# A change to a kernel

A Trainium2 kernel in Tile for eight cores. Each change is traced through the code before it is run; then its result is given, and at the end why.

## The inputs

From the reference program:

~~~python
kernel_name = 'mk_prb_d2_jaxref_r8_00fd4c'
~~~

The reference program's inputs, by name, type and shape, before any split over the cores:

~~~text
L0_attn_query: bfloat16 [2, 512, 256]
L0_attn_w_q: bfloat16 [256, 2048]
L0_attn_b_q: bfloat16 [2048]
L0_attn_w_k: bfloat16 [256, 2048]
L0_attn_b_k: bfloat16 [2048]
L0_attn_w_v: bfloat16 [256, 2048]
L0_attn_b_v: bfloat16 [2048]
L0_attn_w_o: bfloat16 [2048, 256]
L0_attn_b_o: bfloat16 [256]
L0_ffn_sim_matrix: bfloat16 [256, 32]
L0_ffn_gates: bfloat16 [32]
L0_ffn_w_q: bfloat16 [32, 64, 256]
L0_ffn_w_k: bfloat16 [32, 64, 256]
L0_ffn_w_v: bfloat16 [32, 64, 256]
L0_ffn_o_weights: bfloat16 [32, 64, 256]
L1_attn_Wq: bfloat16 [256, 256]
L1_attn_bq: bfloat16 [256]
L1_attn_Wk: bfloat16 [256, 256]
L1_attn_bk: bfloat16 [256]
L1_attn_Wv: bfloat16 [256, 256]
L1_attn_bv: bfloat16 [256]
L1_attn_Wo: bfloat16 [256, 256]
L1_attn_bo: bfloat16 [256]
L1_ffn_gate_weight: bfloat16 [8, 256]
L1_ffn_gate_up_proj: bfloat16 [8, 1024, 256]
L1_ffn_down_proj: bfloat16 [8, 256, 512]
~~~

## The kernel

This version passes the check below. Parts that the changes do not touch are left out, as marked.

~~~python
import math
from contextlib import ExitStack
import ml_dtypes
import numpy as np
import concourse.bass as bass
import concourse.tile as tile
from concourse import mybir
from concourse.libnrt import (
    PhysicalAddress,
    get_dma_mask_from_physical,
    logical_to_physical_core_id,
)
BF = mybir.dt.bfloat16
F32 = mybir.dt.float32
U32 = mybir.dt.uint32
POOL = mybir.EngineType.Pool
ALU = mybir.AluOpType
ACTF = mybir.ActivationFunctionType
AX = mybir.AxisListType
NEG = -1e30
C8 = ("core_a", "core_b", "hbm")
C4 = ("core_b", "hbm")
# ... lines 23 to 35 left out
def _peers(arm):
    base = arm.logical - arm.logical % 8
    res = []
    for r in range(8):
        ph = logical_to_physical_core_id(base + r, arm.node_id_4)
        res.append((PhysicalAddress.from_phys(ph), get_dma_mask_from_physical(arm.pa.phys, ph)))
    return res
def _pick(masks, per):
    taken = 0
    res = [0] * len(masks)
    for k in sorted(range(len(masks)), key=lambda i: bin(masks[i]).count("1")):
        free = [e for e in range(16) if (masks[k] >> e) & 1 and not (taken >> e) & 1][:per]
        assert len(free) == per, (masks, per)
        res[k] = sum(1 << e for e in free)
        taken |= res[k]
    return res
def _consts():
# ... lines 53 to 63 left out
    iota8 = np.tile(np.arange(8, dtype=np.float32)[None, :], (128, 1))
# ... lines 65 to 73 left out
    for _ in range(3):
# ... lines 75 to 92 left out
def kernel(tc, ins, outs):
    nc = tc.nc
    PE, ACT, DVE, GP, SP = nc.tensor, nc.scalar, nc.vector, nc.gpsimd, nc.sync
    ET = mybir.EngineType
    I = ins
# ... lines 98 to 105 left out
    with (
        tc.sbuf_pool(name="sb", bufs=1) as sb,
        tc.sbuf_pool(name="wk", bufs=3) as wk,
        tc.psum_pool(name="psA", bufs=3) as psA,
        tc.psum_pool(name="psB", bufs=2) as psB,
        tc.psum_pool(name="psC", bufs=3) as psC,
        tc.manual_schedule(engines={ET.PE, ET.Activation, ET.DVE, ET.Pool, ET.SP}),
    ):
        def T(shape, dt, name):
            return sb.tile(shape, dt, name=name)
        def two(shape, dt, name):
            return [T(shape, dt, name + "ab"[k]) for k in range(2)]
        recv1 = two([128, 2, 256], BF, "recv1")
        XT = two([128, 8, 2, 64], BF, "XT")
# ... lines 120 to 140 left out
        simb = T([128, 2, 32], BF, "simb")
# ... lines 142 to 147 left out
        fv = T([128, 16, 256], BF, "fv")
        SP.dma_start(out=fv[:], in_=I["L0_ffn_w_v"].rearrange("e (s h) c -> (e s) h c", s=4))
        fo = T([128, 16, 256], BF, "fo")
# ... lines 151 to 176 left out
        qkv = qk_d[:, 0, :].rearrange("p (g n c) -> p g n c", g=4, n=4)
# ... lines 178 to 182 left out
        jdv = DVE.partition_id() % 4
# ... lines 184 to 209 left out
        xnT = T([128, 2, 512], BF, "xnT")
        def ln0_stats(hf):
            for t in (2 * hf, 2 * hf + 1):
                st = wk.tile([128, 6], F32, name="bnst")
                DVE.bn_stats(out=st[:], in_=xt[:, t, :])
                DVE.bn_aggr(out=mv0[:, t, :], in_=st[:])
            ve = T([128, 2], F32, "ve0%d" % hf)
            DVE.tensor_scalar(out=ve[:], in0=mv0[:, 2 * hf:2 * hf + 2, 1], scalar1=1e-5, scalar2=None, op0=ALU.add)
            GP.tensor_tensor(out=rs0[:, 2 * hf:2 * hf + 2], in0=ve[:], in1=mh[:], op=ALU.pow)
        def ln0_norm(hf):
            for t in (2 * hf, 2 * hf + 1):
                DVE.tensor_scalar(out=xnb[:, t, :], in0=xt[:, t, :], scalar1=mv0[:, t, 0:1], scalar2=rs0[:, t:t + 1], op0=ALU.subtract, op1=ALU.mult)
        def ln0_T(hf):
            pt = psB.tile([128, 2, 256], BF, name="tpb", tag="b")
            for a in range(2):
                for t in range(2):
                    PE.transpose(pt[:, a, t * 128:(t + 1) * 128], xnb[:, 2 * hf + t, a * 128:(a + 1) * 128], ident)
            DVE.tensor_copy(out=xnT[:, :, 256 * hf:256 * hf + 256], in_=pt[:])
        bT = T([128, 12], F32, "bT")
        bqs = T([128, 4], F32, "bqs")
        def bias0():
            pb = psC.tile([128, 12], BF, name="pbias", tag="c")
            PE.transpose(pb[:], brow[:], ident[0:12, 0:12])
            DVE.tensor_copy(out=bT[:], in_=pb[:])
            DVE.tensor_scalar(out=bqs[:], in0=bT[:, 0:4], scalar1=SC0, scalar2=None, op0=ALU.mult)
        qT = T([128, 4, 512], BF, "qT")
        kT = T([128, 4, 512], BF, "kT")
        vv = T([128, 4, 4, 129], BF, "vv")
        GP.memset(vv[:, :, :, 128:129], 1.0)
        def qk_proj(h, hf):
            c0 = 256 * hf
            pq = psA.tile([128, 512], F32, name="pq", tag="a")
            for k, nm in enumerate("qk"):
                for a in range(2):
                    PE.matmul(pq[:, 256 * k:256 * k + 256], lhsT=wsb[nm][:, a, h * 128:(h + 1) * 128], rhs=xnT[:, a, c0:c0 + 256], start=a == 0, stop=a == 1)
            ACT.activation(out=qT[:, h, c0:c0 + 256], in_=pq[:, 0:256], func=ACTF.Identity, bias=bqs[:, h:h + 1], scale=SC0)
            ACT.activation(out=kT[:, h, c0:c0 + 256], in_=pq[:, 256:512], func=ACTF.Identity, bias=bT[:, 4 + h:5 + h])
        def v_proj(t):
            pv = psA.tile([128, 512], F32, name="pv", tag="a")
            for a in range(2):
                PE.matmul(pv[:], lhsT=xnT[:, a, t * 128:(t + 1) * 128], rhs=wsb["v"][:, a, :], start=a == 0, stop=a == 1)
            dst, src = vv[:, t, :, 0:128], pv[:].rearrange("p (h d) -> p h d", h=4)
            if t % 2:
                ACT.copy(out=dst, in_=src)
            else:
                DVE.tensor_copy(out=dst, in_=src)
        OT = two([128, 4, 256], BF, "OT")
        class Unit:
            def mx(self):
                self.nm = wk.tile([128, 1], F32, name="nm", bufs=6)
                DVE.tensor_reduce(out=self.nm[:], in_=self.S[:, 0:self.N], axis=AX.X, op=ALU.max, negate=True)
            def e(self):
                N = self.N
                self.P = wk.tile([128, 512], BF, name="P", bufs=5)
                ACT.activation(out=self.P[:, 0:N], in_=self.S[:, 0:N], func=ACTF.Exp, bias=self.nm[:])
            def t1(self):
                N, pp, eng = self.N, self.pp, self.ev
                self.PT = wk.tile([128, 512], BF, name="PT", bufs=4)
                if eng:
                    ACT.copy(out=self.PT[:, 0:N], in_=pp[:, 0:N])
                else:
                    DVE.tensor_copy(out=self.PT[:, 0:N], in_=pp[:, 0:N])
        pos = {}
        class U0(Unit):
            ev = 0
            def __init__(self, h, n):
                self.h, self.n, self.N = h, n, 128 * (n + 1)
            def s(self):
                h, n, N = self.h, self.n, self.N
                self.S = psA.tile([128, 512], F32, name="S", tag="a")
                PE.matmul(self.S[:, 0:N], lhsT=qT[:, h, n * 128:(n + 1) * 128], rhs=kT[:, h, 0:N], start=True, stop=True)
                PE.matmul(self.S[:, N - 128:N], lhsT=ident, rhs=maskd, start=False, stop=True, skip_group_check=True)
            def t0(self):
                pp = psB.tile([128, 512], BF, name="pp", tag="b")
                for kb in range(self.n + 1):
                    PE.transpose(pp[:, kb * 128:(kb + 1) * 128], self.P[:, kb * 128:(kb + 1) * 128], ident)
                self.pp = pp
            def p(self):
                h, n = self.h, self.n
                n2 = n % 2
                if n2 == 0:
                    pos[0] = psC.tile([128, 2, 129], F32, name="po", tag="c")
# ... lines 292 to 294 left out
                if n2:
                    rr = wk.tile([128, 2], F32, name="rr")
                    DVE.reciprocal(out=rr[:], in_=po[:, :, 128])
                    self.O = wk.tile([128, 2, 128], BF, name="On", bufs=3)
                    for k in range(2):
                        ACT.activation(out=self.O[:, k, :], in_=po[:, k, 0:128], func=ACTF.Copy, scale=rr[:, k:k + 1])
            def q(self):
                h, n = self.h, self.n
                if n % 2:
                    pt = psB.tile([128, 2, 128], BF, name="pot", tag="b")
                    for k in range(2):
                        PE.transpose(pt[:, k, :], self.O[:, k, :], ident)
                    dst = OT[n // 2][:, h, :].rearrange("p (j n i) -> p n j i", n=2, j=4)
                    src = pt[:].rearrange("p n (j i) -> p n j i", j=4)
                    if h % 2:
                        ACT.activation(out=dst, in_=src, func=ACTF.Identity, bias=bT[:, 8 + h:9 + h])
                    else:
                        DVE.tensor_scalar(out=dst, in0=src, scalar1=bT[:, 8 + h:9 + h], scalar2=None, op0=ALU.add)
        wvd = T([128, 2, 64], BF, "wvd")
        wodT = T([128, 2, 64], BF, "wodT")
        wod = T([64, 256], BF, "wod")
        cT = T([64, 128], BF, "cT")
        def gating():
            rsp = T([128, 4, 2], BF, "rsp")
            DVE.tensor_copy(out=rsp[:, :, 0], in_=rs0[:])
            DVE.tensor_tensor(out=rsp[:, :, 1], in0=rs0[:], in1=rsp[:, :, 0], op=ALU.subtract)
            mr = T([128, 4], F32, "mr")
            DVE.tensor_tensor(out=mr[:], in0=rs0[:], in1=mv0[:, :, 0], op=ALU.mult)
            mrp = T([128, 4, 2], BF, "mrp")
            DVE.tensor_copy(out=mrp[:, :, 0], in_=mr[:])
            DVE.tensor_tensor(out=mrp[:, :, 1], in0=mr[:], in1=mrp[:, :, 0], op=ALU.subtract)
            ps = psC.tile([128, 3, 2], F32, name="psr", tag="c")
            for a in range(2):
                for t in range(4):
                    PE.matmul(ps[:, a, :], lhsT=xt[:, t, a * 128:(a + 1) * 128], rhs=rsp[:, t, :], start=t == 0, stop=t == 3)
            for t in range(4):
                PE.matmul(ps[:, 2, :], lhsT=onesb[:], rhs=mrp[:, t, :], start=t == 0, stop=t == 3)
            yield
            sm = T([128, 2, 33], F32, "sm")
            simf = T([128, 2, 32], F32, "simf")
            GP.tensor_copy(out=simf[:], in_=simb[:])
            DVE.tensor_tensor(out=sm[:, :, 0:32], in0=simb[:], in1=simb[:], op=ALU.mult)
            s3 = T([128, 3], F32, "s3")
            DVE.tensor_reduce(out=s3[:], in_=ps[:], axis=AX.X, op=ALU.add)
            sr = T([128, 2], F32, "sr")
            DVE.tensor_scalar(out=sr[:], in0=s3[:, 0:2], scalar1=s3[:, 2:3], scalar2=None, op0=ALU.subtract)
            DVE.tensor_tensor(out=sm[:, :, 32], in0=sr[:], in1=sr[:], op=ALU.mult)
            srb = T([128, 2, 128], F32, "srb")
            for a in range(2):
                DVE.tensor_scalar(out=srb[:, a, :], in0=onesf[:], scalar1=sr[:, a:a + 1], scalar2=None, op0=ALU.mult)
            pn = psC.tile([128, 72], F32, name="pn", tag="c")
            for a in range(2):
                PE.matmul(pn[0:33, 64:65], lhsT=sm[:, a, :], rhs=onesf[:, 0:1], start=a == 0, stop=a == 1)
            for a in range(2):
                PE.matmul(pn[:, 0:32], lhsT=srb[:, a, :], rhs=simf[:, a, :], start=a == 0, stop=a == 1)
            yield
            nrm = T([33, 1], F32, "nrm")
# ... lines 352 to 354 left out
            rn = T([33, 1], F32, "rn")
            GP.tensor_tensor(out=rn[:], in0=nrm[:], in1=mh[0:33, 0:1], op=ALU.pow)
            yield
            th = T([128, 32], F32, "th")
            ACT.activation(out=th[:], in_=gatb[:], func=ACTF.Tanh, scale=0.5)
            dg = T([33, 33], F32, "dg")
            DVE.tensor_scalar(out=dg[:], in0=id33, scalar1=rn[:], scalar2=None, op0=ALU.mult)
            pr = psC.tile([128, 33], F32, name="prn", tag="c")
            PE.matmul(pr[:], lhsT=onesf[0:33, :], rhs=dg[:], start=True, stop=True)
            yield
            DVE.tensor_scalar(out=th[:], in0=th[:], scalar1=0.5, scalar2=0.5, op0=ALU.mult, op1=ALU.add)
            rnb = T([128, 33], F32, "rnb")
            DVE.tensor_copy(out=rnb[:], in_=pr[:])
# ... lines 368 to 371 left out
            nM = T([128, 1], F32, "nM")
            DVE.tensor_reduce(out=nM[:], in_=gr[:], axis=AX.X, op=ALU.max, negate=True)
            mk = T([128, 32], F32, "mk")
            DVE.tensor_scalar(out=mk[:], in0=lg[:], scalar1=0.0, scalar2=None, op0=ALU.is_gt)
            er = T([128, 32], F32, "er")
            ACT.activation(out=er[:], in_=gr[:], func=ACTF.Exp, bias=nM[:])
            yield
            act = T([128, 1], F32, "act")
            DVE.tensor_reduce(out=act[:], in_=mk[:], axis=AX.X, op=ALU.max)
            ina = T([128, 1], F32, "ina")
            DVE.tensor_scalar(out=ina[:], in0=act[:], scalar1=-1.0, scalar2=1.0, op0=ALU.mult, op1=ALU.add)
# ... lines 383 to 388 left out
            ce = T([128, 32], F32, "ce")
            DVE.scalar_tensor_tensor(out=ce[:], in0=lg[:], scalar=lc[:], in1=tri, op0=ALU.is_equal, op1=ALU.mult)
            DVE.tensor_tensor(out=cg[:], in0=cg[:], in1=ce[:], op=ALU.add)
            gc = T([128, 1], F32, "gc")
            DVE.tensor_scalar(out=gc[:], in0=lc[:], scalar1=0.0, scalar2=None, op0=ALU.max)
            ec = T([128, 1], F32, "ec")
            ACT.activation(out=ec[:], in_=gc[:], func=ACTF.Exp, bias=nM[:])
            yield
            rank = T([128, 1], F32, "rank")
            DVE.tensor_reduce(out=rank[:], in_=cg[:], axis=AX.X, op=ALU.add)
            fb = T([128, 1], F32, "fb")
            DVE.scalar_tensor_tensor(out=fb[:], in0=rank[:], scalar=16.0, in1=ina[:], op0=ALU.is_lt, op1=ALU.mult)
# ... lines 401 to 406 left out
            DVE.reciprocal(out=dn[:], in_=dn[:])
            DVE.scalar_tensor_tensor(out=ec[:], in0=ec[:], scalar=mc[:], in1=dn[:], op0=ALU.mult, op1=ALU.mult)
            R = T([128, 4], BF, "R")
            DVE.tensor_scalar(out=R[:], in0=rm, scalar1=ec[:], scalar2=None, op0=ALU.mult)
            yield
            for src, dst in ((fv, wvd), (fo, wodT)):
                pw = psC.tile([128, 2, 16, 4], F32, name="pw", tag="c")
                for a in range(2):
                    for h in range(16):
                        PE.matmul(pw[:, a, h, :], lhsT=src[:, h, a * 128:(a + 1) * 128], rhs=R[:], start=True, stop=True)
                DVE.tensor_copy(out=dst[:].rearrange("p a f -> p (a f)"), in_=pw[:].rearrange("p a h s -> p (a h s)"))
                yield
            pz = psC.tile([64, 256], BF, name="pz", tag="c")
            for a in range(2):
                PE.transpose(pz[:, a * 128:(a + 1) * 128], wodT[:, a, :], ident)
            DVE.tensor_copy(out=wod[:], in_=pz[:])
            xoT = T([128, 2, 4, 32], BF, "xoT")
            for a in range(2):
                DVE.tensor_copy(
                    out=xoT[:, a, :, :],
                    in_=xnT[:, a, :].rearrange("p (n j i) -> p n j i", n=4, j=4)[:, :, bass.ds(jdv, 1), :].rearrange("p n o i -> p n (o i)"),
                )
            pc = psC.tile([64, 128], F32, name="pc", tag="c")
            for a in range(2):
                PE.matmul(pc[:], lhsT=wvd[:, a, :], rhs=xoT[:, a, :, :].rearrange("p n i -> p (n i)"), start=a == 0, stop=a == 1)
            DVE.tensor_copy(out=cT[:], in_=pc[:])
            yield
        guT = T([128, 2, 1024], BF, "guT")
        dpT = T([128, 4, 256], BF, "dpT")
        gwT = T([128, 2, 8], BF, "gwT")
        bT1 = T([64, 12], F32, "bT1")
        def ffn_prep():
            pgw = psC.tile([128, 32], BF, name="pgw", tag="c")
            for a in range(2):
                PE.transpose(pgw[:, 8 * a:8 * a + 8], gw[:, a * 128:(a + 1) * 128], ident[0:8, 0:8])
            PE.transpose(pgw[0:64, 16:28], brow1[:], ident[0:12, 0:12])
            DVE.tensor_copy(out=gwT[:].rearrange("p a e -> p (a e)"), in_=pgw[:, 0:16])
            DVE.tensor_copy(out=bT1[:], in_=pgw[0:64, 16:28])
            yield
            for a in range(2):
                for hh in range(2):
                    pt = psC.tile([128, 512], BF, name="ptw", tag="c")
                    for t in range(4):
                        PE.transpose(pt[:, t * 128:(t + 1) * 128], gu[:, 4 * hh + t, a * 128:(a + 1) * 128], ident)
                    DVE.tensor_copy(out=guT[:, a, 512 * hh:512 * hh + 512], in_=pt[:])
                    yield
            for t2 in range(2):
                pt = psC.tile([128, 2, 256], BF, name="ptw", tag="c")
                for t in range(2):
                    for a in range(2):
                        PE.transpose(pt[:, t, a * 128:(a + 1) * 128], dpw[:, a, (2 * t2 + t) * 128:(2 * t2 + t + 1) * 128], ident)
                ACT.activation(out=dpT[:, 2 * t2:2 * t2 + 2, :], in_=pt[:], func=ACTF.Copy, scale=0.5)
                yield
        part = two([128, 2, 256], BF, "part")
        xT1 = two([128, 2, 64], BF, "xT1")
# ... lines 462 to 466 left out
        fin = two([64, 256], BF, "fin")
# ... lines 468 to 471 left out
        stack = ExitStack()
        def open_collective():
            nonlocal cc, s1, s2, skv, s3, s4
            GP.memset(recv4[0][:], 0)
            GP.memset(recv4[1][:], 0)
            cc = stack.enter_context(tc.collective(
                replica_groups=[list(range(8))],
                shared_outs=[t[:] for t in (*recv1, *XT, *recvK, *recvV, *recv3, *recv4)],
                sems=10,
            ))
            s1, s2, skv, s3, s4 = (cc.sems[2 * k:2 * k + 2] for k in range(5))
        def arms():
            for arm in tc.SwitchCoreId([POOL], n=256):
                yield arm.logical % 8, _peers(arm)
        def xfer(peer, mask, sem, pieces):
            d = lambda ap: bass.Dst(ap, rid=peer.rid, pnc=peer.pnc, write_sem=sem.sem)
            if len(pieces) == 1:
                return bass.RemoteDMATransfer(dma_engine_mask=mask, srcs=[pieces[0][0]], dsts=[d(pieces[0][1])], alu_op=0)
            return bass.RemoteDMATransfer(dma_engine_mask=mask, pieces=[([s], [d(t)]) for s, t in pieces], alu_op=0)
        def out_proj(hf):
            pp = psC.tile([128, 2, 256], F32, name="ppart", tag="c")
            for jp in range(2):
                for h in range(4):
                    PE.matmul(pp[:, jp, :], lhsT=OT[hf][:, h, jp * 128:(jp + 1) * 128], rhs=wo[:, h, :], start=h == 0, stop=h == 3)
            ACT.copy(out=part[hf][:], in_=pp[:])
            for me, pr in arms():
                b, m = me - me % 4, me % 4
                ms = _pick([pr[b + k][1] for k in range(4)], 4)
                cc.remote_dma_fused([
                    xfer(pr[b + k][0], ms[k], s1[hf],
                         [(part[hf][64 * (k % 2):64 * (k % 2) + 64, k // 2, :], recv1[hf][64 * (m % 2):64 * (m % 2) + 64, m // 2, :])])
                    for k in range(4)])
            cc.wait_inc(s1[hf], 16, acquire=[recv1[hf][:]])
        def token_chain(hf):
            px = psC.tile([64, 256], F32, name="px", tag="c")
            PE.matmul(px[:], lhsT=onesb[0:1, 0:64], rhs=bo[:, 0, :], start=True, stop=False)
            PE.matmul(px[:], lhsT=cT[:, 64 * hf:64 * hf + 64], rhs=wod[:], start=False, stop=False)
            for r in range(2):
                PE.matmul(px[:], lhsT=id2, rhs=recv1[hf][:, r, :], start=False, stop=r == 1)
            DVE.tensor_tensor(out=x1[hf][:], in0=px[:], in1=xo[hf][:], op=ALU.add)
            st = wk.tile([64, 6], F32, name="bnst1")
            DVE.bn_stats(out=st[:], in_=x1[hf][:])
            mv = T([64, 2], F32, "mv1%d" % hf)
            DVE.bn_aggr(out=mv[:], in_=st[:])
            ve = T([64, 1], F32, "ve1%d" % hf)
            DVE.tensor_scalar(out=ve[:], in0=mv[:, 1:2], scalar1=1e-5, scalar2=None, op0=ALU.add)
            rs = T([64, 1], F32, "rs1%d" % hf)
            GP.tensor_tensor(out=rs[:], in0=ve[:], in1=mh[0:64, 0:1], op=ALU.pow)
            yield
            xh = wk.tile([64, 256], BF, name="xh", bufs=2)
            DVE.tensor_scalar(out=xh[:], in0=x1[hf][:], scalar1=mv[:, 0:1], scalar2=rs[:], op0=ALU.subtract, op1=ALU.mult)
            pt = psC.tile([128, 2, 64], BF, name="pt1", tag="c")
            for a in range(2):
                PE.transpose(pt[:, a, :], xh[:, a * 128:(a + 1) * 128], ident[0:64, 0:64])
            DVE.tensor_copy(out=xT1[hf][:], in_=pt[:])
            xTd = wk.tile([128, 2, 2, 64], BF, name="xTd", bufs=2)
            ACT.copy(out=xTd[:], in_=pt[:].unsqueeze(2).to_broadcast([128, 2, 2, 64]))
            for me, pr in arms():
                ms = _pick([pr[k][1] for k in range(8)], 2)
                cc.remote_dma_fused([xfer(pr[k][0], ms[k], s2[hf], [(xT1[hf][:], XT[hf][:, me, :, :])]) for k in range(8)])
            cc.wait_inc(s2[hf], 16, acquire=[XT[hf][:]])
            pk = psC.tile([128, 4, 64], F32, name="pk1", tag="c")
            for g in range(4):
                for a in range(2):
                    PE.matmul(pk[:, g, :], lhsT=w1k[:, a, g * 64:g * 64 + 128], rhs=xT1[hf][:, a, :], start=a == 0, stop=a == 1)
            pv = psC.tile([64, 256], F32, name="pv1", tag="c")
            for a in range(2):
                PE.matmul(pv[:], lhsT=xT1[hf][:, a, :], rhs=w1v[:, a, :], start=a == 0, stop=a == 1)
            ACT.copy(out=V1[hf][:, :, 0:64], in_=pv[:].rearrange("p (g d) -> p g d", g=4))
            DVE.tensor_tensor(
                out=K1[hf][:], in0=pk[0:64, :, :], in1=bT1[:, 4:8].unsqueeze(2).to_broadcast([64, 4, 64]), op=ALU.add)
            for me, pr in arms():
                b, m = me - me % 4, me % 4
# ... lines 545 to 549 left out
                    for k in range(4)])
            cc.wait_inc(skv[hf], 16, acquire=[recvK[hf][:], recvV[hf][:]])
            yield
            pq = psC.tile([128, 4, 64], F32, name="pq1", tag="c")
            for g in range(4):
                for a in range(2):
                    PE.matmul(pq[:, g, :], lhsT=w1q[:, a, g * 64:g * 64 + 128], rhs=xT1[hf][:, a, :], start=a == 0, stop=a == 1)
            Q1 = wk.tile([64, 4, 64], BF, name="Q1", bufs=2)
            DVE.tensor_tensor(out=Q1[:], in0=pq[0:64, :, :], in1=bT1[:, 0:4].unsqueeze(2).to_broadcast([64, 4, 64]), op=ALU.add)
            for g in range(4):
                (DVE if g < 2 else GP).tensor_tensor(
                    out=Qz[hf][0:64, g, :].rearrange("p (n h i) -> p n h i", n=2, h=4),
                    in0=Q1[:, g, :].rearrange("p (n i) -> p n i", n=2).unsqueeze(2).to_broadcast([64, 2, 4, 32]),
                    in1=blk4.unsqueeze(1).unsqueeze(3).to_broadcast([64, 2, 4, 32]), op=ALU.mult)
            xf = wk.tile([64, 256], F32, name="xf", bufs=2)
            GP.tensor_scalar(out=xf[:], in0=x1[hf][:], scalar1=mv[:, 0:1], scalar2=rs[:], op0=ALU.subtract, op1=ALU.mult)
            xl = wk.tile([64, 256], BF, name="xl", bufs=2)
            GP.tensor_tensor(out=xl[:], in0=xf[:], in1=xh[:], op=ALU.subtract)
            yield
            yield
            pt2 = psC.tile([128, 2, 64], BF, name="pt2", tag="c")
            for a in range(2):
                PE.transpose(pt2[:, a, :], xl[:, a * 128:(a + 1) * 128], ident[0:64, 0:64])
            xTl = wk.tile([128, 2, 2, 64], BF, name="xTl", bufs=2)
            DVE.tensor_copy(out=xTl[:], in_=pt2[:].unsqueeze(2).to_broadcast([128, 2, 2, 64]))
            yield
            pr_ = psC.tile([128, 8], F32, name="prt", tag="c")
            for k, src in enumerate((xTd, xTl)):
                for a in range(2):
                    PE.matmul(pr_[:], lhsT=src[:, a, :, :].rearrange("p d t -> p (d t)"), rhs=gwT[:, a, :], start=k == 0 and a == 0, stop=k == 1 and a == 1)
            nm = lambda s: s + str(hf)
            lr = T([128, 8], F32, nm("lr"))
            DVE.tensor_copy(out=lr[:], in_=pr_[:])
            mx = T([128, 8], F32, nm("mx"))
            DVE.max(out=mx[:], in_=lr[:])
            ix = T([128, 8], U32, nm("ix"))
            DVE.max_index(out=ix[:], in_max=mx[:], in_values=lr[:])
            ixf = T([128, 2], F32, nm("ixf"))
            DVE.tensor_copy(out=ixf[:], in_=ix[:, 0:2])
            dl = T([128, 1], F32, nm("dl"))
            DVE.tensor_tensor(out=dl[:], in0=mx[:, 1:2], in1=mx[:, 0:1], op=ALU.subtract)
            e2 = T([128, 1], F32, nm("e2"))
            ACT.activation(out=e2[:], in_=dl[:], func=ACTF.Exp)
            yield
            ww = T([128, 2], F32, nm("ww"))
# ... lines 595 to 611 left out
        def ffn1(hf):
            hT = wk.tile([128, 4, 512], BF, name="hT", bufs=2)
            for it in range(4):
                pgt = psA.tile([128, 512], F32, name="pgt", tag="a")
                for a in range(2):
                    PE.matmul(pgt[:], lhsT=guT[:, a, it * 128:(it + 1) * 128], rhs=XT[hf][:, :, a, :], start=a == 0, stop=a == 1)
                put = psC.tile([128, 512], F32, name="put", tag="c")
                for a in range(2):
                    PE.matmul(put[:], lhsT=guT[:, a, 512 + it * 128:512 + (it + 1) * 128], rhs=XT[hf][:, :, a, :], start=a == 0, stop=a == 1)
                th = wk.tile([128, 512], BF, name="th", bufs=3)
                ACT.activation(out=th[:], in_=pgt[:], func=ACTF.Tanh, scale=0.5)
                sg = wk.tile([128, 512], BF, name="sg", bufs=3)
                DVE.scalar_tensor_tensor(out=sg[:], in0=th[:], scalar=1.0, in1=pgt[:], op0=ALU.add, op1=ALU.mult)
                DVE.tensor_tensor(out=hT[:, it, :], in0=put[:], in1=sg[:], op=ALU.mult)
                yield
            for rp in range(2):
                py = psC.tile([128, 2, 256], F32, name="py", tag="c")
                for r in range(2):
                    for it in range(4):
                        PE.matmul(py[:, r, :], lhsT=hT[:, it, (2 * rp + r) * 128:(2 * rp + r + 1) * 128], rhs=dpT[:, it, :], start=it == 0, stop=it == 3)
                ACT.copy(out=ysend[hf][:, 2 * rp:2 * rp + 2, :], in_=py[:])
                if rp == 0:
                    yield
            for me, pr in arms():
                ms = _pick([pr[k][1] for k in range(8)], 2)
                cc.remote_dma_fused([
                    xfer(pr[k][0], ms[k], s3[hf],
                         [(ysend[hf][64 * (k % 2):64 * (k % 2) + 64, k // 2, :], recv3[hf][64 * (me % 2):64 * (me % 2) + 64, me // 2, :])])
                    for k in range(8)])
            cc.wait_inc(s3[hf], 16, acquire=[recv3[hf][:]])
            yield
        class U1(Unit):
            @property
            def ev(self):
                return self.n % 2
            def __init__(self, g, n):
                self.g, self.n, self.N = g, n, 128 * (n + 1)
            def s(self):
                g, n, N = self.g, self.n, self.N
                hf, n2 = n // 2, n % 2
                self.S = psA.tile([128, 512], F32, name="S1", tag="a")
                for k in range(hf + 1):
                    c1 = 256 if k < hf else N
                    PE.matmul(
                        self.S[:, 256 * k:c1].rearrange("p (n r i) -> p n r i", r=4, i=32),
                        lhsT=Qz[hf][:, g, n2 * 128:(n2 + 1) * 128],
                        rhs=recvK[k][:, :, g, 0:(c1 - 256 * k) // 4].rearrange("p r (n i) -> p n r i", i=32),
                        start=True, stop=True)
                PE.matmul(self.S[:, N - 128:N], lhsT=ident, rhs=mask1[:], start=False, stop=True, skip_group_check=True)
            def t0(self):
                pp = psB.tile([128, 512], BF, name="pp1", tag="b")
                for kb in range(self.n + 1):
                    PE.transpose(pp[:, kb * 128:(kb + 1) * 128], self.P[:, kb * 128:(kb + 1) * 128], ident)
                self.pp = pp
            def p(self):
                g, n = self.g, self.n
                hf, n2 = n // 2, n % 2
                if n2 == 0:
                    pos[4] = psC.tile([128, 2, 65], F32, name="po1", tag="c")
# ... lines 671 to 673 left out
                if n2:
                    rr = wk.tile([128, 2], F32, name="rr1")
                    DVE.reciprocal(out=rr[:], in_=po[:, :, 64])
                    self.O = wk.tile([128, 2, 64], BF, name="Om")
                    for k in range(2):
                        DVE.scalar_tensor_tensor(out=self.O[:, k, :], in0=po[:, k, 0:64], scalar=rr[:, k:k + 1], in1=hmk, op0=ALU.mult, op1=ALU.mult)
            def q(self):
                g, n = self.g, self.n
                if n % 2:
                    pcm = psB.tile([64, 64], F32, name="pcm", tag="b")
                    for k in range(2):
                        PE.matmul(pcm[:, 32 * k:32 * k + 32], lhsT=self.O[:, k, :], rhs=id32, start=True, stop=True)
                    ACT.activation(out=OTc[n // 2][:, g, :], in_=pcm[:], func=ACTF.Identity, bias=bT1[:, 8 + g:9 + g])
        def final(hf):
            pf = psC.tile([64, 256], F32, name="pf", tag="c")
            PE.matmul(pf[:], lhsT=onesb[0:1, 0:64], rhs=bo[:, 1, :], start=True, stop=False)
            for e in range(4):
                PE.matmul(pf[:], lhsT=Dw[hf][:, e, :], rhs=recv3[hf][:, e, :], start=False, stop=False)
            for g in range(4):
                PE.matmul(pf[:], lhsT=OTc[hf][:, g, :], rhs=wo1[:, g, :], start=False, stop=g == 3)
            DVE.tensor_tensor(out=fin[hf][:], in0=pf[:], in1=x1[hf][:], op=ALU.add)
            for me, pr in arms():
                cc.remote_dma_fused([xfer(pr[0][0], pr[0][1], s4[hf], [(fin[hf][:, :], recv4[hf][:, me, :])])])
                if me == 0:
                    cc.wait_inc(s4[hf], 96, acquire=[recv4[hf][:]])
            for n in range(2):
                for a in range(2):
                    SP.dma_start(
                        out=out[a].rearrange("(n j i) c -> n i j c", n=4, j=4)[2 * hf + n],
                        in_=recv4[hf][32 * n:32 * n + 32, 4 * a:4 * a + 4, :])
        ln0_stats(0)
        ln0_norm(0)
        ln0_T(0)
        bias0()
        qk_proj(0, 0)
        ln0_stats(1)
        qk_proj(1, 0)
        units = [U0(h, n) for h in range(4) for n in (0, 1)] + [U0(h, n) for h in range(4) for n in (2, 3)]
        units += [None] * 4
        units += [U1(g, n) for g in range(4) for n in (0, 1)] + [U1(g, n) for g in range(4) for n in (2, 3)]
        tasks = []
        def call(f, *a):
            def g():
                f(*a)
                yield
            return g()
        def qkv_rest():
            v_proj(0)
            ln0_norm(1)
            yield
            ln0_T(1)
            qk_proj(2, 0)
            yield
            v_proj(1)
            yield
            qk_proj(3, 0)
            yield
            v_proj(2)
            yield
            qk_proj(0, 1)
            yield
            v_proj(3)
            yield
            for h in (1, 2, 3):
                qk_proj(h, 1)
                yield
        at = {
            0: [("qkv", ())],
            1: [("gating", ())],
            6: [("open", ())],
            8: [("prep", ())],
            12: [("op", (0,))],
            15: [("tok", (0,))],
            18: [("ffn", (0,))],
            21: [("op", (1,))],
            24: [("tok", (1,))],
            28: [("ffn", (1,))],
            33: [("fin", (0,))],
            40: [("fin", (1,))],
        }
        L = len(units)
        total = L + 5
        def stage(k, nm):
            if 0 <= k < L and units[k] is not None:
                getattr(units[k], nm)()
        r = 0
        while r < total or tasks or r <= max(at):
            stage(r - 3, "t0")
            stage(r, "s")
            stage(r - 1, "mx")
            stage(r - 1, "e")
            stage(r - 3, "t1")
            stage(r - 4, "p")
            stage(r - 5, "q")
            for f, a in at.get(r, ()):
                fn = dict(qkv=qkv_rest, gating=gating, prep=ffn_prep, op=out_proj, tok=token_chain, ffn=ffn1, fin=final, open=open_collective)[f]
                if f in ("op", "fin", "open"):
                    tasks.append(call(fn, *a))
                else:
                    tasks.append(fn(*a))
            for t in list(tasks):
                try:
                    next(t)
                except StopIteration:
                    tasks.remove(t)
            r += 1
        stack.close()
~~~

## The check

Each version is built for the chip and then run in the instruction-level simulator with its race detector on. The run must end, and the outputs must be finite and agree with the reference within bounds. A version can fail by a data race, a semaphore race, a deadlock, NaN or inf, wrong values, a read of memory that it has not written, or a refusal by the build. The simulator fills memory that was never written with NaN and refuses most reads of bytes that still belong to an earlier tile. Tile gives a tile its slot at its first write; tiles of one tag take their slots in the order in which the code first writes them, while other ready work may be reordered; a deadlock over slots is found when the kernel is built.

## Change 1, to the kernel above

~~~diff
--- before.py
+++ after.py
@@ -106,9 +106,9 @@
     with (
         tc.sbuf_pool(name="sb", bufs=1) as sb,
         tc.sbuf_pool(name="wk", bufs=3) as wk,
-        tc.psum_pool(name="psA", bufs=3) as psA,
+        tc.psum_pool(name="psA", bufs=2) as psA,
         tc.psum_pool(name="psB", bufs=2) as psB,
-        tc.psum_pool(name="psC", bufs=3) as psC,
+        tc.psum_pool(name="psC", bufs=4) as psC,
         tc.manual_schedule(engines={ET.PE, ET.Activation, ET.DVE, ET.Pool, ET.SP}),
     ):
         def T(shape, dt, name):
@@ -238,21 +238,25 @@
         GP.memset(vv[:, :, :, 128:129], 1.0)
         def qk_proj(h, hf):
             c0 = 256 * hf
-            pq = psA.tile([128, 512], F32, name="pq", tag="a")
+            pq = psC.tile([128, 512], F32, name="pq", tag="c")
             for k, nm in enumerate("qk"):
                 for a in range(2):
                     PE.matmul(pq[:, 256 * k:256 * k + 256], lhsT=wsb[nm][:, a, h * 128:(h + 1) * 128], rhs=xnT[:, a, c0:c0 + 256], start=a == 0, stop=a == 1)
+            yield
             ACT.activation(out=qT[:, h, c0:c0 + 256], in_=pq[:, 0:256], func=ACTF.Identity, bias=bqs[:, h:h + 1], scale=SC0)
-            ACT.activation(out=kT[:, h, c0:c0 + 256], in_=pq[:, 256:512], func=ACTF.Identity, bias=bT[:, 4 + h:5 + h])
+            DVE.tensor_scalar(out=kT[:, h, c0:c0 + 256], in0=pq[:, 256:512], scalar1=bT[:, 4 + h:5 + h], scalar2=None, op0=ALU.add)
+            yield
         def v_proj(t):
-            pv = psA.tile([128, 512], F32, name="pv", tag="a")
+            pv = psC.tile([128, 512], F32, name="pv", tag="c")
             for a in range(2):
                 PE.matmul(pv[:], lhsT=xnT[:, a, t * 128:(t + 1) * 128], rhs=wsb["v"][:, a, :], start=a == 0, stop=a == 1)
+            yield
             dst, src = vv[:, t, :, 0:128], pv[:].rearrange("p (h d) -> p h d", h=4)
             if t % 2:
                 ACT.copy(out=dst, in_=src)
             else:
                 DVE.tensor_copy(out=dst, in_=src)
+            yield
         OT = two([128, 4, 256], BF, "OT")
         class Unit:
             def mx(self):
@@ -315,6 +319,7 @@
         wod = T([64, 256], BF, "wod")
         cT = T([64, 128], BF, "cT")
         def gating():
+            yield
             rsp = T([128, 4, 2], BF, "rsp")
             DVE.tensor_copy(out=rsp[:, :, 0], in_=rs0[:])
             DVE.tensor_tensor(out=rsp[:, :, 1], in0=rs0[:], in1=rsp[:, :, 0], op=ALU.subtract)
@@ -323,6 +328,11 @@
             mrp = T([128, 4, 2], BF, "mrp")
             DVE.tensor_copy(out=mrp[:, :, 0], in_=mr[:])
             DVE.tensor_tensor(out=mrp[:, :, 1], in0=mr[:], in1=mrp[:, :, 0], op=ALU.subtract)
+            sm = T([128, 2, 33], F32, "sm")
+            simf = T([128, 2, 32], F32, "simf")
+            GP.tensor_copy(out=simf[:], in_=simb[:])
+            DVE.tensor_tensor(out=sm[:, :, 0:32], in0=simb[:], in1=simb[:], op=ALU.mult)
+            yield
             ps = psC.tile([128, 3, 2], F32, name="psr", tag="c")
             for a in range(2):
                 for t in range(4):
@@ -330,10 +340,6 @@
             for t in range(4):
                 PE.matmul(ps[:, 2, :], lhsT=onesb[:], rhs=mrp[:, t, :], start=t == 0, stop=t == 3)
             yield
-            sm = T([128, 2, 33], F32, "sm")
-            simf = T([128, 2, 32], F32, "simf")
-            GP.tensor_copy(out=simf[:], in_=simb[:])
-            DVE.tensor_tensor(out=sm[:, :, 0:32], in0=simb[:], in1=simb[:], op=ALU.mult)
             s3 = T([128, 3], F32, "s3")
             DVE.tensor_reduce(out=s3[:], in_=ps[:], axis=AX.X, op=ALU.add)
             sr = T([128, 2], F32, "sr")
@@ -342,6 +348,7 @@
             srb = T([128, 2, 128], F32, "srb")
             for a in range(2):
                 DVE.tensor_scalar(out=srb[:, a, :], in0=onesf[:], scalar1=sr[:, a:a + 1], scalar2=None, op0=ALU.mult)
+            yield
             pn = psC.tile([128, 72], F32, name="pn", tag="c")
             for a in range(2):
                 PE.matmul(pn[0:33, 64:65], lhsT=sm[:, a, :], rhs=onesf[:, 0:1], start=a == 0, stop=a == 1)
@@ -356,9 +363,11 @@
             GP.tensor_tensor(out=rn[:], in0=nrm[:], in1=mh[0:33, 0:1], op=ALU.pow)
             yield
             th = T([128, 32], F32, "th")
+            yield
             ACT.activation(out=th[:], in_=gatb[:], func=ACTF.Tanh, scale=0.5)
             dg = T([33, 33], F32, "dg")
             DVE.tensor_scalar(out=dg[:], in0=id33, scalar1=rn[:], scalar2=None, op0=ALU.mult)
+            yield
             pr = psC.tile([128, 33], F32, name="prn", tag="c")
             PE.matmul(pr[:], lhsT=onesf[0:33, :], rhs=dg[:], start=True, stop=True)
             yield
@@ -373,6 +382,7 @@
             DVE.tensor_reduce(out=nM[:], in_=gr[:], axis=AX.X, op=ALU.max, negate=True)
             mk = T([128, 32], F32, "mk")
             DVE.tensor_scalar(out=mk[:], in0=lg[:], scalar1=0.0, scalar2=None, op0=ALU.is_gt)
+            yield
             er = T([128, 32], F32, "er")
             ACT.activation(out=er[:], in_=gr[:], func=ACTF.Exp, bias=nM[:])
             yield
@@ -391,6 +401,7 @@
             DVE.tensor_tensor(out=cg[:], in0=cg[:], in1=ce[:], op=ALU.add)
             gc = T([128, 1], F32, "gc")
             DVE.tensor_scalar(out=gc[:], in0=lc[:], scalar1=0.0, scalar2=None, op0=ALU.max)
+            yield
             ec = T([128, 1], F32, "ec")
             ACT.activation(out=ec[:], in_=gc[:], func=ACTF.Exp, bias=nM[:])
             yield
@@ -409,26 +420,29 @@
             R = T([128, 4], BF, "R")
             DVE.tensor_scalar(out=R[:], in0=rm, scalar1=ec[:], scalar2=None, op0=ALU.mult)
             yield
-            for src, dst in ((fv, wvd), (fo, wodT)):
+            xoT = T([128, 2, 4, 32], BF, "xoT")
+            for k, (src, dst) in enumerate(((fv, wvd), (fo, wodT))):
                 pw = psC.tile([128, 2, 16, 4], F32, name="pw", tag="c")
                 for a in range(2):
                     for h in range(16):
                         PE.matmul(pw[:, a, h, :], lhsT=src[:, h, a * 128:(a + 1) * 128], rhs=R[:], start=True, stop=True)
+                    yield
+                    if a == 0:
+                        DVE.tensor_copy(
+                            out=xoT[:, k, :, :],
+                            in_=xnT[:, k, :].rearrange("p (n j i) -> p n j i", n=4, j=4)[:, :, bass.ds(jdv, 1), :].rearrange("p n o i -> p n (o i)"),
+                        )
+                        yield
                 DVE.tensor_copy(out=dst[:].rearrange("p a f -> p (a f)"), in_=pw[:].rearrange("p a h s -> p (a h s)"))
                 yield
             pz = psC.tile([64, 256], BF, name="pz", tag="c")
             for a in range(2):
                 PE.transpose(pz[:, a * 128:(a + 1) * 128], wodT[:, a, :], ident)
+            pc = psC.tile([64, 128], F32, name="pc", tag="c")
+            for a in range(2):
+                PE.matmul(pc[:], lhsT=wvd[:, a, :], rhs=xoT[:, a, :, :].rearrange("p n i -> p (n i)"), start=a == 0, stop=a == 1)
+            yield
             DVE.tensor_copy(out=wod[:], in_=pz[:])
-            xoT = T([128, 2, 4, 32], BF, "xoT")
-            for a in range(2):
-                DVE.tensor_copy(
-                    out=xoT[:, a, :, :],
-                    in_=xnT[:, a, :].rearrange("p (n j i) -> p n j i", n=4, j=4)[:, :, bass.ds(jdv, 1), :].rearrange("p n o i -> p n (o i)"),
-                )
-            pc = psC.tile([64, 128], F32, name="pc", tag="c")
-            for a in range(2):
-                PE.matmul(pc[:], lhsT=wvd[:, a, :], rhs=xoT[:, a, :, :].rearrange("p n i -> p (n i)"), start=a == 0, stop=a == 1)
             DVE.tensor_copy(out=cT[:], in_=pc[:])
             yield
         guT = T([128, 2, 1024], BF, "guT")
@@ -440,6 +454,7 @@
             for a in range(2):
                 PE.transpose(pgw[:, 8 * a:8 * a + 8], gw[:, a * 128:(a + 1) * 128], ident[0:8, 0:8])
             PE.transpose(pgw[0:64, 16:28], brow1[:], ident[0:12, 0:12])
+            yield
             DVE.tensor_copy(out=gwT[:].rearrange("p a e -> p (a e)"), in_=pgw[:, 0:16])
             DVE.tensor_copy(out=bT1[:], in_=pgw[0:64, 16:28])
             yield
@@ -448,6 +463,7 @@
                     pt = psC.tile([128, 512], BF, name="ptw", tag="c")
                     for t in range(4):
                         PE.transpose(pt[:, t * 128:(t + 1) * 128], gu[:, 4 * hh + t, a * 128:(a + 1) * 128], ident)
+                    yield
                     DVE.tensor_copy(out=guT[:, a, 512 * hh:512 * hh + 512], in_=pt[:])
                     yield
             for t2 in range(2):
@@ -455,6 +471,7 @@
                 for t in range(2):
                     for a in range(2):
                         PE.transpose(pt[:, t, a * 128:(a + 1) * 128], dpw[:, a, (2 * t2 + t) * 128:(2 * t2 + t + 1) * 128], ident)
+                yield
                 ACT.activation(out=dpT[:, 2 * t2:2 * t2 + 2, :], in_=pt[:], func=ACTF.Copy, scale=0.5)
                 yield
         part = two([128, 2, 256], BF, "part")
@@ -493,6 +510,7 @@
             for jp in range(2):
                 for h in range(4):
                     PE.matmul(pp[:, jp, :], lhsT=OT[hf][:, h, jp * 128:(jp + 1) * 128], rhs=wo[:, h, :], start=h == 0, stop=h == 3)
+            yield
             ACT.copy(out=part[hf][:], in_=pp[:])
             for me, pr in arms():
                 b, m = me - me % 4, me % 4
@@ -502,12 +520,14 @@
                          [(part[hf][64 * (k % 2):64 * (k % 2) + 64, k // 2, :], recv1[hf][64 * (m % 2):64 * (m % 2) + 64, m // 2, :])])
                     for k in range(4)])
             cc.wait_inc(s1[hf], 16, acquire=[recv1[hf][:]])
-        def token_chain(hf):
+            yield
+        def token_chain(hf, quick):
             px = psC.tile([64, 256], F32, name="px", tag="c")
             PE.matmul(px[:], lhsT=onesb[0:1, 0:64], rhs=bo[:, 0, :], start=True, stop=False)
             PE.matmul(px[:], lhsT=cT[:, 64 * hf:64 * hf + 64], rhs=wod[:], start=False, stop=False)
             for r in range(2):
                 PE.matmul(px[:], lhsT=id2, rhs=recv1[hf][:, r, :], start=False, stop=r == 1)
+            yield
             DVE.tensor_tensor(out=x1[hf][:], in0=px[:], in1=xo[hf][:], op=ALU.add)
             st = wk.tile([64, 6], F32, name="bnst1")
             DVE.bn_stats(out=st[:], in_=x1[hf][:])
@@ -517,12 +537,16 @@
             DVE.tensor_scalar(out=ve[:], in0=mv[:, 1:2], scalar1=1e-5, scalar2=None, op0=ALU.add)
             rs = T([64, 1], F32, "rs1%d" % hf)
             GP.tensor_tensor(out=rs[:], in0=ve[:], in1=mh[0:64, 0:1], op=ALU.pow)
-            yield
+            if not quick:
+                yield
+                yield
             xh = wk.tile([64, 256], BF, name="xh", bufs=2)
             DVE.tensor_scalar(out=xh[:], in0=x1[hf][:], scalar1=mv[:, 0:1], scalar2=rs[:], op0=ALU.subtract, op1=ALU.mult)
+            yield
             pt = psC.tile([128, 2, 64], BF, name="pt1", tag="c")
             for a in range(2):
                 PE.transpose(pt[:, a, :], xh[:, a * 128:(a + 1) * 128], ident[0:64, 0:64])
+            yield
             DVE.tensor_copy(out=xT1[hf][:], in_=pt[:])
             xTd = wk.tile([128, 2, 2, 64], BF, name="xTd", bufs=2)
             ACT.copy(out=xTd[:], in_=pt[:].unsqueeze(2).to_broadcast([128, 2, 2, 64]))
@@ -530,6 +554,7 @@
                 ms = _pick([pr[k][1] for k in range(8)], 2)
                 cc.remote_dma_fused([xfer(pr[k][0], ms[k], s2[hf], [(xT1[hf][:], XT[hf][:, me, :, :])]) for k in range(8)])
             cc.wait_inc(s2[hf], 16, acquire=[XT[hf][:]])
+            yield
             pk = psC.tile([128, 4, 64], F32, name="pk1", tag="c")
             for g in range(4):
                 for a in range(2):
@@ -537,6 +562,7 @@
             pv = psC.tile([64, 256], F32, name="pv1", tag="c")
             for a in range(2):
                 PE.matmul(pv[:], lhsT=xT1[hf][:, a, :], rhs=w1v[:, a, :], start=a == 0, stop=a == 1)
+            yield
             ACT.copy(out=V1[hf][:, :, 0:64], in_=pv[:].rearrange("p (g d) -> p g d", g=4))
             DVE.tensor_tensor(
                 out=K1[hf][:], in0=pk[0:64, :, :], in1=bT1[:, 4:8].unsqueeze(2).to_broadcast([64, 4, 64]), op=ALU.add)
@@ -554,6 +580,7 @@
             for g in range(4):
                 for a in range(2):
                     PE.matmul(pq[:, g, :], lhsT=w1q[:, a, g * 64:g * 64 + 128], rhs=xT1[hf][:, a, :], start=a == 0, stop=a == 1)
+            yield
             Q1 = wk.tile([64, 4, 64], BF, name="Q1", bufs=2)
             DVE.tensor_tensor(out=Q1[:], in0=pq[0:64, :, :], in1=bT1[:, 0:4].unsqueeze(2).to_broadcast([64, 4, 64]), op=ALU.add)
             for g in range(4):
@@ -570,6 +597,7 @@
             pt2 = psC.tile([128, 2, 64], BF, name="pt2", tag="c")
             for a in range(2):
                 PE.transpose(pt2[:, a, :], xl[:, a * 128:(a + 1) * 128], ident[0:64, 0:64])
+            yield
             xTl = wk.tile([128, 2, 2, 64], BF, name="xTl", bufs=2)
             DVE.tensor_copy(out=xTl[:], in_=pt2[:].unsqueeze(2).to_broadcast([128, 2, 2, 64]))
             yield
@@ -577,6 +605,7 @@
             for k, src in enumerate((xTd, xTl)):
                 for a in range(2):
                     PE.matmul(pr_[:], lhsT=src[:, a, :, :].rearrange("p d t -> p (d t)"), rhs=gwT[:, a, :], start=k == 0 and a == 0, stop=k == 1 and a == 1)
+            yield
             nm = lambda s: s + str(hf)
             lr = T([128, 8], F32, nm("lr"))
             DVE.tensor_copy(out=lr[:], in_=pr_[:])
@@ -588,6 +617,7 @@
             DVE.tensor_copy(out=ixf[:], in_=ix[:, 0:2])
             dl = T([128, 1], F32, nm("dl"))
             DVE.tensor_tensor(out=dl[:], in0=mx[:, 1:2], in1=mx[:, 0:1], op=ALU.subtract)
+            yield
             e2 = T([128, 1], F32, nm("e2"))
             ACT.activation(out=e2[:], in_=dl[:], func=ACTF.Exp)
             yield
@@ -612,12 +642,13 @@
         def ffn1(hf):
             hT = wk.tile([128, 4, 512], BF, name="hT", bufs=2)
             for it in range(4):
-                pgt = psA.tile([128, 512], F32, name="pgt", tag="a")
+                pgt = psC.tile([128, 512], F32, name="pgt", tag="c")
                 for a in range(2):
                     PE.matmul(pgt[:], lhsT=guT[:, a, it * 128:(it + 1) * 128], rhs=XT[hf][:, :, a, :], start=a == 0, stop=a == 1)
                 put = psC.tile([128, 512], F32, name="put", tag="c")
                 for a in range(2):
                     PE.matmul(put[:], lhsT=guT[:, a, 512 + it * 128:512 + (it + 1) * 128], rhs=XT[hf][:, :, a, :], start=a == 0, stop=a == 1)
+                yield
                 th = wk.tile([128, 512], BF, name="th", bufs=3)
                 ACT.activation(out=th[:], in_=pgt[:], func=ACTF.Tanh, scale=0.5)
                 sg = wk.tile([128, 512], BF, name="sg", bufs=3)
@@ -629,6 +660,7 @@
                 for r in range(2):
                     for it in range(4):
                         PE.matmul(py[:, r, :], lhsT=hT[:, it, (2 * rp + r) * 128:(2 * rp + r + 1) * 128], rhs=dpT[:, it, :], start=it == 0, stop=it == 3)
+                yield
                 ACT.copy(out=ysend[hf][:, 2 * rp:2 * rp + 2, :], in_=py[:])
                 if rp == 0:
                     yield
@@ -691,6 +723,7 @@
                 PE.matmul(pf[:], lhsT=Dw[hf][:, e, :], rhs=recv3[hf][:, e, :], start=False, stop=False)
             for g in range(4):
                 PE.matmul(pf[:], lhsT=OTc[hf][:, g, :], rhs=wo1[:, g, :], start=False, stop=g == 3)
+            yield
             DVE.tensor_tensor(out=fin[hf][:], in0=pf[:], in1=x1[hf][:], op=ALU.add)
             for me, pr in arms():
                 cc.remote_dma_fused([xfer(pr[0][0], pr[0][1], s4[hf], [(fin[hf][:, :], recv4[hf][:, me, :])])])
@@ -701,15 +734,16 @@
                     SP.dma_start(
                         out=out[a].rearrange("(n j i) c -> n i j c", n=4, j=4)[2 * hf + n],
                         in_=recv4[hf][32 * n:32 * n + 32, 4 * a:4 * a + 4, :])
+            yield
         ln0_stats(0)
         ln0_norm(0)
         ln0_T(0)
         bias0()
-        qk_proj(0, 0)
+        for _ in qk_proj(0, 0):
+            pass
         ln0_stats(1)
-        qk_proj(1, 0)
         units = [U0(h, n) for h in range(4) for n in (0, 1)] + [U0(h, n) for h in range(4) for n in (2, 3)]
-        units += [None] * 4
+        units += [None] * 5
         units += [U1(g, n) for g in range(4) for n in (0, 1)] + [U1(g, n) for g in range(4) for n in (2, 3)]
         tasks = []
         def call(f, *a):
@@ -718,63 +752,56 @@
                 yield
             return g()
         def qkv_rest():
-            v_proj(0)
+            yield from qk_proj(1, 0)
             ln0_norm(1)
-            yield
+            yield from v_proj(0)
             ln0_T(1)
-            qk_proj(2, 0)
-            yield
-            v_proj(1)
-            yield
-            qk_proj(3, 0)
-            yield
-            v_proj(2)
-            yield
-            qk_proj(0, 1)
-            yield
-            v_proj(3)
-            yield
+            yield from qk_proj(2, 0)
+            yield from v_proj(1)
+            yield from qk_proj(3, 0)
+            yield from v_proj(2)
+            yield from qk_proj(0, 1)
+            yield from v_proj(3)
             for h in (1, 2, 3):
-                qk_proj(h, 1)
-                yield
+                yield from qk_proj(h, 1)
         at = {
             0: [("qkv", ())],
             1: [("gating", ())],
-            6: [("open", ())],
-            8: [("prep", ())],
+            5: [("open", ())],
+            7: [("prep", ())],
             12: [("op", (0,))],
-            15: [("tok", (0,))],
+            15: [("tok", (0, False))],
             18: [("ffn", (0,))],
-            21: [("op", (1,))],
-            24: [("tok", (1,))],
+            20: [("op", (1,))],
+            23: [("tok", (1, False))],
             28: [("ffn", (1,))],
             33: [("fin", (0,))],
-            40: [("fin", (1,))],
+            41: [("fin", (1,))],
         }
         L = len(units)
-        total = L + 5
+        total = L + 4
         def stage(k, nm):
             if 0 <= k < L and units[k] is not None:
                 getattr(units[k], nm)()
-        r = 0
-        while r < total or tasks or r <= max(at):
-            stage(r - 3, "t0")
-            stage(r, "s")
-            stage(r - 1, "mx")
-            stage(r - 1, "e")
-            stage(r - 3, "t1")
-            stage(r - 4, "p")
-            stage(r - 5, "q")
-            for f, a in at.get(r, ()):
-                fn = dict(qkv=qkv_rest, gating=gating, prep=ffn_prep, op=out_proj, tok=token_chain, ffn=ffn1, fin=final, open=open_collective)[f]
-                if f in ("op", "fin", "open"):
-                    tasks.append(call(fn, *a))
-                else:
-                    tasks.append(fn(*a))
+        def step():
             for t in list(tasks):
                 try:
                     next(t)
                 except StopIteration:
                     tasks.remove(t)
+        r = 0
+        while r < total or tasks or r <= max(at):
+            for f, a in at.get(r, ()):
+                fn = dict(qkv=qkv_rest, gating=gating, prep=ffn_prep, op=out_proj, tok=token_chain, ffn=ffn1, fin=final, open=open_collective)[f]
+                tasks.append(call(fn, *a) if f == "open" else fn(*a))
+            step()
+            stage(r - 1, "mx")
+            stage(r - 1, "e")
+            stage(r - 3, "p")
+            stage(r - 4, "q")
+            stage(r, "s")
+            stage(r - 2, "t0")
+            step()
+            stage(r - 2, "t1")
             r += 1
         stack.close()
~~~

### Trace

1. The hunks in order.
- Pools: psA 3→2, psC 3→4, psB 2.
- `qk_proj`, `v_proj`: tiles move from psA tag "a" to psC tag "c"; a yield falls between matmul and evacuation; the `kT` evacuation moves from ACT to DVE.
- `gating`: extra yields; `sm`, `simf` earlier; `xoT` copied inside the `pw` loop; `pz` and `pc` now open together.
- `ffn_prep`, `out_proj`, `token_chain`, `ffn1`, `final`: a yield between PE writes and their readers; `pgt` moves to psC; `token_chain` takes `quick`.
- Preloop: `qk_proj(0, 0)` is drained, and `qk_proj(1, 0)` moves into `qkv_rest`.
- Units: 5 Nones instead of 4. `at` rounds shift, and `total` is L+4.
- Main loop: two `step()` calls per round, with stages mx, e, p, q, s, t0 between them and t1 last.

2. PSUM space: 2 + 2 + 4 = 8 banks. Every psC tile is at most 2 KiB per partition (`[128, 512]` F32 is exactly 2048 bytes). The total fits.

3. psA and psB. `S` of unit k is written in round k and read by `mx`, `e` in round k+1, before the `s` of k+1, so two slots suffice. `pp` is written by `t0` and read by `t1` in the same round, with step B between. Only `ln0_T(1)` touches psB in a step, at round 2 in step A, and it reads its tile at once. Closed.

4. Is q/k/v written before its readers? `qkv_rest` advances twice a round (A before the stages, B after `t0`). Head 1 is evacuated in 0B and first read by `s(2)`. Head 2 is evacuated in 2B, read in round 4; head 3 in 4B, read in round 6. `v` tiles 0 to 3 are evacuated in 1B, 3B, 5B, 7B, while `p(0)` runs in round 3, `p(1)` in round 4, `p(8)` in round 11. Head 0 second half: 6B, read in round 8; heads 1, 2, 3: 8B, 9B, 10B, read in rounds 10, 12, 14. Closed.

5. The DVE `kT` evacuation: `tensor_scalar` with PSUM input, SBUF output and pointer scalar `bT[:, 4 + h:5 + h]`. The Trainium skill's PSUM page lets VectorE read PSUM and limits it to one tensor input there, with pointer scalars not counting. Legal. `bT` comes from `bias0()` before the loop.

6. Attention end. L = 16 + 5 + 16 = 37. The last `q` is unit 36 at round 40 = L+3, inside `total` = 41. `final(1)` starts at round 41, after `OTc[1]` is complete. `final(0)` at 33 follows `q(28)` at round 32. Closed.

7. Later producers. `token_chain(0)` starts in 15A; `wod`, `cT` come in gating's 24th advance, at 12B. `Qz[0]` comes from the 10th token advance, 19B; `U1` starts at round 21. `Qz[1]` comes at 27B, and unit 29 starts at round 29. Closed on order of writing.

8. psC occupancy, the new pressure. Does any point have five tiles open? A tile is open from its first PE write until its last reader. `po` is opened by `p` of an even unit k in round k+3 and read only after `p` of unit k+1 in round k+4. So it stays open through step B of the odd round and step A of the next even round.
- 3A to 4: `pv`, `pn`, `po`, then at most `pn`, `po`, `pq`: 3.
- Round 5: `pn`, `pv`, `prn`, `po`: 4, taking `pn` as open until 5B.
- 8A: `po`, `pq`, `pw`, `ptw`: 4.
- 9 after `p`: `pq`, `pw`, `ptw`, `po`: 4.
- 10A: the same four kinds: 4.

9. Round 12A. Gating's n-th advance in A of round r is n = 2r−1, by the visible yields, so 23 at r = 12: the advance that writes `pz` and `pc` and yields. (Parts of gating are left out; a yield there would shift this count.) `ffn_prep` starts in 7A, so its 11th advance falls in 12A: the first `dpw` tile, `ptw`, then yield. `12: [("op", (0,))]` adds `out_proj(0)`, which writes `ppart` in that same step. `p(8)`, n = 2, opened `po` in round 11; `p(9)` comes only after step A. Open together: `po`, `pz`, `pc`, `ptw`, `ppart`. That is five against `bufs=4`.

10. Can one of the first four be freed before `ppart` is written? The readers are emitted as follows.
- `pz`, `pc`: `DVE.tensor_copy(out=wod[:], in_=pz[:])` and the `cT` copy, in 12B.
- `ptw`: `ACT.activation(out=dpT[...])`, in 12B.
- `po`: `DVE.reciprocal(out=rr[:], in_=po[:, :, 128])` and the ACT scaling in `p(9)`.
Ahead of the 12B DVE copies on DVE stands that reciprocal, which needs the PE matmuls of `p(9)`. Those stand behind `ppart` on PE. On ACT the scaling with `rr` stands ahead of the `dpT` evacuation. With each engine in program order, as `tc.manual_schedule(engines={ET.PE, ET.Activation, ET.DVE, ...})` indicates, PE waits for a slot, DVE waits for PE, and ACT waits for DVE. The cycle closes.

11. Could reordering break it? It could if PE were allowed to issue the matmuls of `p(9)` ahead of `ppart`; `po` already holds its slot, so that would work. Listing PE under a manual schedule speaks against it. The passing code stays within three under the same count (`pn`, `prn`, `po` at round 4), so nothing in it contradicts program order.

12. Is there a second place, free of the hidden gating lines? Round 18A: `token_chain(0)` from 15A with `quick` False advances px, stats, empty, `xh`, `pt1`, copies, and its seventh advance in 18A writes `pk1` and `pv1`, then yields. `ffn1(0)` starts in 18A and writes `pgt` and `put`, then yields. `po` of unit 14 was opened in round 17 and is closed by `p(15)` after 18A. Five again: `po`, `pk1`, `pv1`, `pgt`, `put`. `put` needs a slot. The `K1`, `V1` and `th` readers are in 18B, behind the `po` readers of `p(15)`, whose matmuls come after `put` on PE. Same cycle, and every yield counted here is printed.

13. Remaining places. 20B: `pt2` beside `pgt`, `put`, `ppart`: 4. 26A: `pk1`, `pv1`, with `po1` closed by then: at most 4 with `ppart` or `py` gone. 28B: `pt2`, `pgt`, `put`, `po1`: 4. 33A: `po1`, `py`, `pf`: 3. These fit.

14. Weighing: dataflow order, legality and space hold. The psC ring is oversubscribed at 12A and again at 18A, by one slot each time, and under in-order engines both are certain on every schedule. The build would find the cycle first. The residual doubt is whether the builder may pull the `p` matmuls forward. Forecast: a deadlock over slots.

Verdict before the run: it deadlocks (chance of passing: 22 in 100).

### Result

The version deadlocked.

~~~text
concourse.bass_interp.DeadlockException: Deadlock detected!
Tile ppart_746 (needed by I-747, InstMatmult from kernel.py::512) is waiting for a slot of tag 'c' of pool 'psC' (bufs=4); all of that tag's slots are held by pc_738, po_715, ptw_741, pz_735.
If the tiles on a line above must be live at the same time, raise bufs= for their tag or give some of them another tag.
Core 0, ins I-748, InstMatmult from kernel.py::512 deadlocked waiting for instruction I-747, InstMatmult from kernel.py::512 to start in instruction I-748
Core 0, ins I-749, InstMatmult from kernel.py::512 deadlocked waiting for instruction I-748, InstMatmult from kernel.py::512 to start in instruction I-749
Core 0, ins I-754, InstMatmult from kernel.py::512 deadlocked waiting for instruction I-750, InstMatmult from kernels/tile_own_2
~~~

## Trying a fix

Steps 8 to 10 found this fault and step 12 its twin at 18A: `ppart_746` waits while `pz_735`, `pc_738`, `ptw_741` and `po_715` fill `psC` (bufs=4). Only `po` spans rounds at both places, so moving it to `psA` cures both; the message is cut at `I-754`.

~~~diff
--- before.py
+++ after.py
@@ -293,5 +293,5 @@
                 n2 = n % 2
                 if n2 == 0:
-                    pos[0] = psC.tile([128, 2, 129], F32, name="po", tag="c")
+                    pos[0] = psA.tile([128, 2, 129], F32, name="po", tag="a")
                 po = pos[0]
                 for kb in range(n + 1):
~~~

Without `po`, `psC` holds four tiles at 12A, 18A and 20B, and with `po1` four at 28B. In `psA`, `mx` and `e` finish the old `S` before `p` opens `po`; then `s` takes the second slot, and the next `p` closes `po` before `s`. Both tags fit exactly, and PSUM stays at eight banks. The risks are a PSUM tile in the left-out lines of `token_chain` and a fault behind the deadlock; both look small. Chance of passing: 84 in 100.

The patched version passed the check.

The pass bears out that the move of `po` removes the wait at 12A and leaves no other for the build to find; the patched version was not run on a chip. The excess at 18A was never met alone, so that half rests on the count. The patch cures the fault. It gives up an overlap: while `po` holds a `psA` slot, `s` must wait until the previous `S` has been read.

## Why change 1 failed

A slot is held until the last reader of its tile is done, and a task that yields between write and reader lets other tasks' writes come ahead of that reader in the code. The excess deadlocks because no holder's last reader can run before the waiting write: those of `po` need the PE matmuls of `p(9)` behind `ppart`, and those of `pz`, `pc` and `ptw` stand behind the readers of `po` on DVE and ACT. The rule comes from the message and from the program order that the manual schedule keeps. In the passing kernel each of these tiles but `po` was evacuated in the advance that wrote it, so they did not add up across tasks.

On a chip. The build stops while the instructions are being ordered, so no program exists and nothing reaches a chip.

The trace in hindsight. The forecast before the change was right, and steps 9 and 10 decided it.

Step 9 rested on gating's partly left-out lines, and step 11 on a reading of PE's order. The printed holders confirm the first. That `po` was still held supports the second: had PE issued the matmuls of `p(9)` ahead of `ppart`, `po` could have been freed.

Step 12's second excess was never reached in the failing run. In the patched version `po` is outside tag "c", which leaves four tiles there, and that version passed.

To carry over. When yields are put between a PSUM tile's writes and its evacuation in interleaved tasks, count for each step every tile of that tag still unread in code order, across all tasks and the pipeline stages, against `bufs`. Where the count is too high, it is a deadlock only if every holder's last reader depends in some way, as here through data and engine order, on the write that waits; a reader on another engine that is free to run gives its slot back.
